# A change to a kernel

A Trainium2 kernel in raw Bass. Each change is traced through the code before it is run; then its result is given, and at the end why.

## The inputs

From the reference program:

~~~python
kernel_name = 'mk_cond_resid_d2_seqx_r4_3362b5'
~~~

The reference program's inputs, by name, type and shape:

~~~text
x: float32 [32, 64, 1024]
itok_B_8_3872: int32 [32]
itok_B_3_7: int32 [32]
L0_cond_log_dt: float32 [64]
L0_cond_C: float32 [64, 64, 2]
L0_cond_log_A_real: float32 [64, 64]
L0_cond_A_imag: float32 [64, 64]
L0_cond_D: float32 [64]
L1_cond_weight: float32 [8, 1024, 1024]
~~~

## The kernel

This version passes the check below. Parts that the changes do not touch are left out, as marked.

~~~python
import math
from contextlib import ExitStack
import concourse.bass as bass
from concourse import mybir
class Chain:
    def __init__(self, engine, semaphore):
# ... lines 7 to 24 stand in the diff
    GH = 8
    NG = H // GH
    NPAIR = GH // 2
    S = 32
    KROW = L + P
    Q = 4
    CQ = NB // Q
    SLOTS = (B + NA) // 2
    SURE = B // 2
    POS = 2 * (SLOTS + 1)
    FIELDS = 8
# ... lines 36 to 41 stand in the diff
    PI_BELOW = 3.141592
    LOG2E = 1.0 / math.log(2.0)
    LN2_HI = 0.693359375
    LN2_LO = math.log(2.0) - LN2_HI
    ctx = ExitStack()
    with ctx:
        def sem(name):
            return ctx.enter_context(nc.semaphore(name))
        def tile(where, name, shape, dt=f32):
            return where.enter_context(nc.sbuf_tensor(name, shape, dt))
        z = tile(ctx, "z", [P, H, COL])
        z_group = z[:, :, :].rearrange("p (g h) n -> p g (h n)", g=NG)
        z_pair = z[:, :, :].rearrange("p (k e) n -> p k e n", e=2)
        z_hcb = z[:, :, :].rearrange("p h (c b) -> p c h b", c=NB)
# ... lines 56 to 61 left out
            x_rev = tile(early, "x_rev", [P, 2, GH * COL])
        w_lo = tile(ctx, "w_lo", [P, NB, L], f32r)
        with ExitStack() as early:
            mag = tile(early, "mag", [P, 2, H, S])
            phase = tile(early, "phase", [P, 2, GH, S])
            turns = tile(early, "turns", [P, 2, GH, S], i32)
            sine = tile(early, "sine", [P, 2, GH, S])
            factor = tile(early, "factor", [P, 2, GH, S])
            swapped = tile(early, "swapped", [P, GH, S])
# ... lines 71 to 83 stand in the diff
        taken = [0]
# ... lines 85 to 93 stand in the diff
        scale2 = small_tile(2 * H, i32)
# ... lines 95 to 131 stand in the diff
        below = ctl_tile(B)
        same = ctl_tile(B)
        rank = ctl_tile(1)
        iota_a = ctl_tile(NA)
        is_a = ctl_tile(NA * B)
        count = ctl_tile(NA)
        pairs_i = ctl_tile(NA, i32)
        less = ctl_tile(NA)
        before = ctl_tile(1)
        pos = ctl_tile(1)
        iota_pos = ctl_tile(POS)
        match = ctl_tile(POS)
        values = ctl_tile(3)
        row = ctl_tile(7 * POS)[0:1, :].rearrange("p (f n) -> p f n", f=7)
        banks = [ctx.enter_context(nc.psum_tensor(f"bank{i}", [P, 512], f32)) for i in range(6)]
        conv_ps = banks[0:NPAIR]
        k_ps = banks[4]
        table_ps = banks[5]
        slot_ps = [[banks[0], banks[1]], [banks[2], banks[3]]]
# ... lines 151 to 158 stand in the diff
        dre_ready = sem("dre_ready")
        e_ready = sem("e_ready")
        mag_ready = sem("mag_ready")
# ... lines 162 to 168 stand in the diff
        factor_ready, swap_ready = sem("factor_ready"), sem("swap_ready")
        left_ready = sem("left_ready")
        skip_ready = sem("skip_ready")
        k_made, k_out = sem("k_made"), sem("k_out")
        k_stored = sem("k_stored")
        zeros_ready, zeros_stored = sem("zeros_ready"), sem("zeros_stored")
# ... lines 175 to 181 stand in the diff
        w_used = sem("w_used")
        z_hi_ready, z_lo_ready = sem("z_hi_ready"), sem("z_lo_ready")
        out_act, out_dve = sem("out_act"), sem("out_dve")
        stored = [sem("stored0"), sem("stored1")]
        all_stored = sem("all_stored")
        NCONST = 16
        block = ctx.enter_context(nc.Block())
        def field(engine, s, f, top):
            return engine.value_load(table[0:1, bass.ds(s * FIELDS + f, 1)], min_val=0, max_val=top)
        def slot_loop(engine, body):
# ... lines 192 to 196 left out
            with engine.Fori(SURE // 2, SLOTS // 2) as t:
                for par in range(2):
                    active = field(engine, 2 * t + par, F_ACTIVE, 1)
                    with engine.If(active == 1):
                        body(2 * t + par, par, t)
        def last_slot(engine, body):
            but_two = engine.value_load(table[0:1, SLOTS * FIELDS + F_NUMBER:SLOTS * FIELDS + F_NUMBER + 1],
                                  min_val=SURE - 2, max_val=SLOTS - 2)
            odd = field(engine, SLOTS, F_ODD, 1)
            with engine.If(odd == 1):
                body(but_two, 0)
            with engine.Else():
# ... lines 209 to 228 stand in the diff
                    sp.wait_ge(x_in_sem, 16 * g)
                if not (isinstance(g, int) and g < 2):
                    sp.wait_ge(conv_done, (g - 1) * NPAIR)
                sp.dma_start(x_rev[:, bass.ds(g % 2, 1), :].rearrange("p o n -> p (o n)"),
                             x_rev_in[bass.ds(g, 1)].rearrange("o p n -> (o p) n")).then_inc(x_rev_in_sem, 16)
                sp.dma_start(z_group[:, bass.ds(g, 1), :].rearrange("p o n -> p (o n)"),
# ... lines 235 to 271 stand in the diff
                        sp.sem_inc(raw_in[q], 16)
            def store_slot(s, par):
                b0 = field(sp, s, F_B0, B - 1)
                b1 = field(sp, s, F_B1, B - 1)
                two = field(sp, s, F_TWO, 1)
                sp.wait_ge(out_act, s + 1)
                sp.wait_ge(out_dve, s + 1)
                sp.dma_start(out[bass.ds(b0, 1)].rearrange("o h n -> (o h) n"),
                             o_tile[0:H, par, :]).then_inc(stored[par], 16)
                sp.dma_start(out[bass.ds(b1, 1)].rearrange("o h n -> (o h) n"),
                             o_tile[H:P, par, :], cond=two == 1).then_inc(stored[par], 16)
# ... lines 283 to 295 left out
        def _(pool):
            chain = Chain(pool, pool_step)
# ... lines 298 to 315 left out
            chain.link(nc.gpsimd.memset(corner, 1.0))
            chain.link(nc.gpsimd.affine_select(out=corner, in_=corner, compare_op=ALU.is_equal, fill=0.0,
                                               base=0, pattern=[[1, S]], channel_multiplier=S))
            chain.link(nc.gpsimd.memset(below, 1.0))
            chain.link(nc.gpsimd.affine_select(out=below, in_=below, compare_op=ALU.is_gt, fill=0.0,
                                               base=0, pattern=[[-1, B]], channel_multiplier=1))
            chain.link(nc.gpsimd.memset(ident[:, :], 1.0))
            chain.link(nc.gpsimd.affine_select(out=ident[:, :], in_=ident[:, :], compare_op=ALU.is_equal, fill=0.0,
# ... lines 324 to 335 stand in the diff
                chain.turn(base + PER * g)
                pool.wait_ge(factor_ready, g + 1)
                if not (isinstance(g, int) and g == 0):
                    pool.wait_ge(k_made, g)
                chain.link(nc.gpsimd.tensor_tensor(left[:, :, :], factor[:, 0, :, :],
                                                   alpha[:, bass.ds(g * GH, GH)].unsqueeze(2).to_broadcast([P, GH, S]),
                                                   ALU.mult))
                pool.wait_ge(swap_ready, 2 * (g + 1))
                chain.link(nc.gpsimd.tensor_tensor(swapped[:, :, :], swapped[:, :, :],
                                                   beta[:, bass.ds(g * GH, GH)].unsqueeze(2).to_broadcast([P, GH, S]),
                                                   ALU.mult))
                nc.gpsimd.tensor_tensor(left[:, :, :], left[:, :, :], swapped[:, :, :], ALU.add).then_inc(left_ready, 1)
                if not (isinstance(g, int) and g == 0):
# ... lines 349 to 357 stand in the diff
                                            z_pair[:, bass.ds(n, 1)].rearrange("p o e n -> p (o e n)"),
                                            mid[:, k % 2, :, :].rearrange("p e n -> p (e n)"), ALU.add).then_inc(added, 1)
            left_factor(0)
            left_factor(1)
            with pool.Fori(0, NG - 2) as g:
                left_factor(g + 2)
                add_masked(g)
            add_masked(NG - 2)
            def add_identity(s):
                for q in range(Q):
                    pool.wait_ge(raw_in[q], 16 * (s + 1))
                    for c in range(CQ * q, CQ * (q + 1)):
# ... lines 370 to 376 stand in the diff
                    add_identity(s)
                with pool.Else():
                    pool.wait_ge(diag_ready, NB * s)
                    pool.sem_inc(diag_ready, NB)
            pool.wait_ge(table_ready, 1)
            with pool.Fori(1, SLOTS) as s:
# ... lines 383 to 415 stand in the diff
                    if not (isinstance(s, int) and s == 0):
                        act.wait_ge(w_used, Q * (s - 1) + q + 1)
# ... lines 418 to 431 stand in the diff
                    act.wait_ge(stored[par], 32 * t)
                nc.scalar.copy(o_tile[:, par, 0:HALF], slot_ps[par][0][:, :]).then_inc(out_act, 1)
            def slot(s, par, t):
                gather_high(s, par)
                first = field(act, s, F_FIRST, 1)
                with act.If(first == 1):
                    split_high(s)
                with act.Else():
                    act.wait_ge(w_hi_ready, Q * s)
                    act.sem_inc(w_hi_ready, Q)
                finish(s - 1, 1 - par, t - 1 + par)
            def finish_last(m, par):
                act.wait_ge(w_used, Q * (m + 2))
                act.wait_ge(stored[par], 16 * (m + (1 - par)))
# ... lines 446 to 453 stand in the diff
        def _(dve):
            v = nc.vector
            chain = Chain(dve, dve_step)
            link = chain.link
            steps = Chain(dve, angle_step)
            def expm1_parts(x, n):
                k, r, e = kint[:, 0:n], rest[:, 0:n], expm[:, 0:n]
                link(v.tensor_scalar(x, x, -87.0, 88.0, ALU.max, ALU.min))
                link(v.tensor_scalar(k, x, LOG2E, None, ALU.mult))
                link(v.scalar_tensor_tensor(r, k, -LN2_HI, x, ALU.mult, ALU.add))
                link(v.scalar_tensor_tensor(r, k, -LN2_LO, r, ALU.mult, ALU.add))
                link(v.tensor_scalar(e, r, 1.0 / math.factorial(7), None, ALU.mult))
                for d in range(6, 0, -1):
                    link(v.scalar_tensor_tensor(e, e, 1.0 / math.factorial(d), r, ALU.add, ALU.mult))
                link(v.tensor_scalar(scale2[:, 0:n], k, 127.0, float(1 << 23), ALU.add, ALU.mult))
            def reduce_angle(r, k, x, quarters, limits, last, link=link):
                if quarters is None:
                    link(v.tensor_scalar(k, x, INV_2PI, None, ALU.mult))
                else:
                    link(v.tensor_scalar(k, x, INV_2PI, quarters, ALU.mult, ALU.add))
                link(v.scalar_tensor_tensor(x, k, -TWO_PI_HI, x, ALU.mult, ALU.add))
# ... lines 475 to 488 stand in the diff
                if not (isinstance(g, int) and g == 0):
                    dve.wait_ge(sine_ready, g)
                steps.link(v.tensor_tensor(phase[:, :, :, :],
                                     phase_dim[:, bass.ds(g * GH, GH)].unsqueeze(1).unsqueeze(3).to_broadcast([P, 2, GH, S]),
                                     power.rearrange("p (e s) -> p e s", e=2).unsqueeze(2).to_broadcast([P, 2, GH, S]),
                                     ALU.mult))
                flat = [a[:, :, :, :].rearrange("p e h s -> p (e h s)") for a in (phase, turns, phase)]
# ... lines 496 to 502 stand in the diff
                                ALU.mult).then_inc(factor_ready, 1)
            def k_rows_out(g):
                dve.wait_ge(k_made, g + 1)
                dve.wait_ge(skip_ready, g + 1)
                if not (isinstance(g, int) and g == 0):
                    dve.wait_ge(k_stored, 16 * g)
                v.tensor_tensor(k_tile[:, :, :].rearrange("a h b -> a (h b)"), k_ps[0:S, 0:GH * S],
                                k_skip[:, :, :].rearrange("a h b -> a (h b)"), ALU.add).then_inc(k_out, 1)
            def mask_pair(g, k):
                n = g * NPAIR + k
                dve.wait_ge(conv_done, n + 1)
                if not (isinstance(n, int) and n < 2):
                    dve.wait_ge(added, n - 1)
                v.tensor_tensor(mid[:, k % 2, :, :], conv_ps[k][:, :].rearrange("p (e n) -> p e n", e=2),
# ... lines 517 to 547 stand in the diff
            link(v.tensor_scalar(same, ids[:, 0:B], own, None, ALU.is_equal))
            link(v.tensor_tensor(same, same, below, ALU.mult))
            link(v.reduce_sum(rank, same, AX))
            is_a3 = is_a.rearrange("p (a b) -> p a b", a=NA)
            link(v.tensor_tensor(is_a3, ids[:, 0:B].unsqueeze(1).to_broadcast([B, NA, B]),
                                 iota_a.unsqueeze(2).to_broadcast([B, NA, B]), ALU.is_equal))
            link(v.reduce_sum(count, is_a3, AX))
            link(v.tensor_scalar(pairs_i, count, 0.5, 0.25, ALU.mult, ALU.add))
            link(v.tensor_scalar(less, iota_a, own, None, ALU.is_lt))
            link(v.tensor_tensor(less, less, pairs_i, ALU.mult))
            link(v.reduce_sum(before, less, AX))
# ... lines 559 to 568 stand in the diff
            link(v_mask)
            dve.wait_ge(table_rows, 1)
            link(v.tensor_copy(row[0:1, 0:3, :], table_ps[0:1, 0:3 * POS].rearrange("p (f n) -> p f n", f=3)))
            there, batch, adapter = (row[0:1, f, :].rearrange("p (s j) -> p j s", j=2) for f in range(3))
# ... lines 573 to 582 left out
            link(v.tensor_copy(out_t[:, F_B0, :], batch[:, 0, :]))
            link(v.tensor_tensor(out_t[:, F_B1, :], batch[:, 1, :], fill, ALU.add))
            link(v.tensor_tensor(out_t[:, F_FIRST, :], change, there[:, 0, :], ALU.mult))
            link(v.tensor_copy(out_t[:, F_ADAPTER, :], adapter[:, 0, :]))
            link(v.tensor_copy(out_t[:, F_TWO, :], there[:, 1, :]))
            link(v.tensor_copy(out_t[:, F_ACTIVE, :], there[:, 0, :]))
            link(v.tensor_scalar(out_t[:, F_NUMBER, ns - 1:ns], number, -2.0, None, ALU.add))
            link(v.tensor_scalar(out_t[:, F_ODD, ns - 1:ns], number, 0.5, -0.25, ALU.mult, ALU.add))
# ... lines 591 to 597 stand in the diff
                mask_pair(g, 0)
                factors(g + 2)
                mask_pair(g, 1)
                mask_pair(g, 2)
                k_rows_out(g + 2)
                mask_pair(g, 3)
            turn(0)
            with dve.Fori(1, NG - 2) as g:
                turn(g)
            for k in range(NPAIR):
                mask_pair(NG - 2, k)
            def split_low(s, q):
                dve.wait_ge(w_hi_ready, Q * s + q + 1)
# ... lines 611 to 626 stand in the diff
                    dve.wait_ge(stored[par], 32 * t)
                v.tensor_copy(o_tile[:, par, HALF:L], slot_ps[par][1][:, :]).then_inc(out_dve, 1)
            def slot(s, par, t):
                gather_low(s, par)
                first = field(dve, s, F_FIRST, 1)
                with dve.If(first == 1):
                    for q in range(Q):
                        split_low(s, q)
                with dve.Else():
                    dve.wait_ge(w_lo_ready, Q * s)
                    dve.sem_inc(w_lo_ready, Q)
                finish(s - 1, 1 - par, t - 1 + par)
            def finish_last(m, par):
# ... lines 640 to 646 stand in the diff
        def _(pe):
            mm = nc.tensor.matmul
            def k_rows_made(g):
                pe.wait_ge(left_ready, g + 1)
                if not (isinstance(g, int) and g == 0):
                    pe.wait_ge(k_out, g)
                for i in range(GH):
                    last = mm(k_ps[0:S, i * S:(i + 1) * S], left[:, i, :], factor[:, 1, i, :], start=True, stop=True)
                last.then_inc(k_made, 1)
            def convolve(g, k):
                pe.wait_ge(strip_in[k], 16 * (g + 1))
                if k == 0:
                    pe.wait_ge(x_rev_in_sem, 16 * (g + 1))
                if not (isinstance(g, int) and g == 0):
                    pe.wait_ge(masked, (g - 1) * NPAIR + k + 1)
                for e in range(2):
                    for d in range(NB):
                        col = (2 * k + e) * COL
                        last = mm(conv_ps[k][:, e * COL + d * B:(e + 1) * COL],
                                  strips[:, k, e, d * P:(d + 1) * P],
# ... lines 667 to 679 stand in the diff
                k_rows_made(g + 2)
                convolve(g, 3)
            turn(0)
            with pe.Fori(1, NG - 2) as g:
                turn(g)
            for g in (NG - 2, NG - 1):
                for k in range(NPAIR):
                    convolve(g, k)
            def slot(s, par, t):
                pe.wait_ge(z_lo_ready, 2 * (s + 1))
# ... lines 690 to 692 left out
                for q in range(Q):
                    pe.wait_ge(w_lo_ready, Q * s + q + 1)
                    for c in range(CQ * q, CQ * (q + 1)):
                        for left_, right in ((z_hi, w_hi), (z_hi, w_lo), (z_lo, w_hi)):
                            for half in range(2):
                                last = mm(slot_ps[par][half][:, :], left_[:, par, c, :],
                                          right[:, c, half * HALF:(half + 1) * HALF],
                                          start=(c == 0 and left_ is z_hi and right is w_hi),
# ... lines 701 to 706 stand in the diff
    import numpy as np
    import concourse.bacc as bacc
    from concourse import mybir as mb
    from concourse.bass_utils import run_bass_kernel_spmd
    x = np.asarray(inputs["x"])
# ... lines 712 to 730 stand in the diff
    nc = bacc.Bacc("TRN2", target_bir_lowering=False, num_devices=1)
    args = [nc.dram_tensor(f"in_{k}", v.shape, mb.dt.from_np(v.dtype), kind="ExternalInput").ap() for k, v in arrays.items()]
    out = nc.dram_tensor("out", (B, H, L), mb.dt.float32, kind="ExternalOutput").ap()
    ssm_conv_then_adapter_kernel(nc, *args, out)
    return run_bass_kernel_spmd(nc, [{f"in_{k}": v for k, v in arrays.items()}], core_ids=[0]).results[0]["out"]
~~~

## The check

Each version is built for the chip and then run in the instruction-level simulator with its race detector on. The run must end, and the outputs must be finite and agree with the reference within bounds. A version can fail by a data race, a semaphore race, a deadlock, NaN or inf, wrong values, a read of memory that it has not written, or a refusal by the build. The simulator fills memory that was never written with NaN and refuses most reads of bytes that still belong to an earlier tile.

## Change 1, to the kernel above

~~~diff
--- before.py
+++ after.py
@@ -7,18 +7,20 @@
         self.engine, self.semaphore, self.base, self.n = engine, semaphore, 0, 0
     def turn(self, base):
         self.base, self.n = base, 0
-    def link(self, instruction):
+    def mark(self, instruction):
         self.n += 1
         instruction.then_inc(self.semaphore, 1)
+    def link(self, instruction):
+        self.mark(instruction)
         self.engine.wait_ge(self.semaphore, self.base + self.n)
-def ssm_conv_then_adapter_kernel(nc, x_in, x_rev_in, ids_in, lens_in, log_dt_in, log_a_in, a_imag_in, c_in, d_in, w_in, out):
+def ssm_conv_then_adapter_kernel(nc, x_in, x_rev_in, control_in, params_in, w_in, out):
     f32, f32r, i32 = mybir.dt.float32, mybir.dt.float32r, mybir.dt.int32
     ALU = mybir.AluOpType
     ACT = mybir.ActivationFunctionType
     AX = mybir.AxisListType.X
     P = 128
     B, H, L = out.shape
-    N = a_imag_in.shape[0]
+    N = P // 2
     NA = w_in.shape[0]
     NB = L // P
     COL = NB * B
@@ -36,6 +38,7 @@
     F_B0, F_B1, F_FIRST, F_ADAPTER, F_TWO, F_ACTIVE, F_NUMBER, F_ODD = range(FIELDS)
     PEEL = 4
     HALF = L // 2
+    MAG_PARTS = ((0, 2 * GH), (2 * GH, H - 2 * GH))
     INV_2PI = 1.0 / (2.0 * math.pi)
     TWO_PI_HI = 6.28125
     TWO_PI_LO = 2.0 * math.pi - TWO_PI_HI
@@ -71,13 +74,12 @@
             left = tile(early, "left", [P, GH, S])
             k_tile = tile(early, "k_tile", [S, GH, S])
             k_skip = tile(early, "k_skip", [S, GH, S])
-            ctl = tile(early, "ctl", [B, 1024])
+            ctl = tile(early, "ctl", [P, 1024])
         w_raw = tile(ctx, "w_raw", [P, NB, L])
-        w_diag = w_raw[:, :, :].rearrange("p c n -> p (c n)")
         with ExitStack() as early:
             strips = tile(early, "strips", [P, NPAIR, 2, L])
             mid = tile(early, "mid", [P, 2, 2, COL])
-            small = tile(early, "small", [P, 36 * H])
+            small = tile(early, "small", [P, 38 * H])
         z_hi = tile(ctx, "z_hi", [P, 2, NB, P], f32r)
         z_lo = tile(ctx, "z_lo", [P, 2, NB, P], f32r)
         o_tile = tile(ctx, "o_tile", [P, 2, L])
@@ -85,9 +87,13 @@
         def small_tile(n, dt=f32, parts=P):
             v = small[0:parts, taken[0]:taken[0] + n]
             taken[0] += n
-            assert taken[0] <= 36 * H
+            assert taken[0] <= 38 * H
             return v if dt == f32 else v.bitcast(dt)
-        exponent = small_tile(2 * H)
+        params = small_tile(6 * H)
+        exponent = params[:, 0:2 * H]
+        a_im, c_ri = params[:, 2 * H:3 * H], params[:, 3 * H:5 * H]
+        c_re, c_im = c_ri[:, 0:H], c_ri[:, H:2 * H]
+        d_row = params[0:S, 5 * H:6 * H]
         kint = small_tile(2 * H, i32)
         rest = small_tile(2 * H)
         expm = small_tile(2 * H)
@@ -95,37 +101,36 @@
         scale2f = scale2.bitcast(f32)
         expd = small_tile(2 * H)
         dt_, ea = expd[:, 0:H], expd[:, H:2 * H]
-        a_im = small_tile(H)
-        c_ri = small_tile(2 * H)
-        c_re, c_im = c_ri[:, 0:H], c_ri[:, H:2 * H]
         dre = small_tile(H)
+        dre_clamped = small_tile(H)
         ang2 = small_tile(2 * H)
         dim = ang2[:, 0:H]
         phase_dim = small_tile(H)
+        angle2 = small_tile(2 * H)
         sin2 = small_tile(2 * H)
-        e_re = small_tile(H)
-        e_im = small_tile(H)
-        n_re = small_tile(H)
-        n_im = small_tile(H)
-        tmp_a = small_tile(H)
-        tmp_b = small_tile(H)
+        e_ri = small_tile(2 * H)
+        c_over_a = ang2
+        signed = c_ri
+        turned = small_tile(2 * H)
+        product = small_tile(2 * H)
+        crossed = small_tile(2 * H)
+        inverse = small_tile(H)
         alpha = small_tile(H)
         beta = small_tile(H)
-        d_row = small_tile(H, parts=S)
         power = small_tile(2 * S)
         cols = small_tile(5)
         quarter, halfpi, sign, lowest, highest = (cols[:, i:i + 1] for i in range(5))
         corner = small_tile(S, parts=S)
         t_iota = small_tile(NB)
-        lens_i = small_tile(B, i32)
-        lens = small_tile(B)
         at = [0]
-        def ctl_tile(n, dt=f32):
-            v = ctl[:, at[0]:at[0] + n]
+        def ctl_tile(n, dt=f32, parts=B):
+            v = ctl[0:parts, at[0]:at[0] + n]
             at[0] += n
             assert at[0] <= 1024
             return v if dt == f32 else v.bitcast(dt)
-        ids_i = ctl_tile(B + 1, i32)
+        control = ctl_tile(2 * B + 1, i32, P)
+        lens_i, ids_i = control[:, 0:B], control[0:B, B:2 * B + 1]
+        lens = ctl_tile(B, parts=P)
         ids = ctl_tile(B + 1)
         wrap = ctl_tile(B + 1)
         own = ids[:, B:B + 1]
@@ -151,8 +156,8 @@
         k_dram = nc.dram_tensor("k_padded", [H, KROW], f32, kind="Internal")
         k_strips = bass.AP(tensor=k_dram, offset=1, ap=[[2 * KROW, H // 2], [1, P], [KROW, 2], [1, L]])
         k_rows = k_dram[:, P:KROW].rearrange("(g h) (a b) -> g a h b", g=NG, a=S)
-        params_in = sem("params_in")
-        control_in = sem("control_in")
+        params_loaded = sem("params_loaded")
+        control_loaded = sem("control_loaded")
         x_in_sem, x_rev_in_sem = sem("x_loaded"), sem("x_rev_loaded")
         consts = sem("consts")
         dve_step, pool_step = sem("dve_step"), sem("pool_step")
@@ -162,7 +167,7 @@
         angles2 = sem("angles2")
         sin2_ready = sem("sin2_ready")
         coef_ready = sem("coef_ready")
-        ctl_ready, slots_placed = sem("ctl_ready"), sem("slots_placed")
+        slots_placed = sem("slots_placed")
         table_rows, table_ready = sem("table_rows"), sem("table_ready")
         angle_step = sem("angle_step")
         angle_ready, sine_ready = sem("angle_ready"), sem("sine_ready")
@@ -175,7 +180,8 @@
         strip_in = [sem(f"strip_in{k}") for k in range(NPAIR)]
         conv_done = sem("conv_done")
         masked = sem("masked")
-        added = sem("added")
+        added, added_last = sem("added"), sem("added_last")
+        early_hi_ready, early_lo_ready = sem("early_hi_ready"), sem("early_lo_ready")
         raw_in = [sem(f"raw_in{q}") for q in range(Q)]
         diag_ready = sem("diag_ready")
         w_hi_ready, w_lo_ready = sem("w_hi_ready"), sem("w_lo_ready")
@@ -209,20 +215,8 @@
                 body(but_two, 1)
         @block.sync
         def _(sp):
-            both = lambda ap: [(0, ap), (N, ap)]
-            for lo, src in both(a_imag_in):
-                sp.dma_start(a_im[lo:lo + N, :], src).then_inc(params_in, 16)
-            for lo, src in both(log_a_in):
-                sp.dma_start(exponent[lo:lo + N, H:2 * H], src).then_inc(params_in, 16)
-            sp.dma_start(exponent[:, 0:H], log_dt_in.to_broadcast([P, H])).then_inc(params_in, 16)
-            for e in range(2):
-                for lo, src in both(c_in[e]):
-                    sp.dma_start(c_ri[lo:lo + N, e * H:(e + 1) * H], src).then_inc(params_in, 16)
-            sp.dma_start(d_row, d_in.to_broadcast([S, H])).then_inc(params_in, 16)
-            sp.dma_start(lens_i, lens_in.to_broadcast([P, B])).then_inc(control_in, 16)
-            sp.dma_start(ids_i[:, 0:B], ids_in.to_broadcast([B, B])).then_inc(control_in, 16)
-            with nc.allow_non_contiguous_dma(reason="one id per partition"):
-                sp.dma_start(ids_i[:, B:B + 1], ids_in.rearrange("a b -> b a")).then_inc(control_in, 16)
+            sp.dma_start(params, params_in).then_inc(params_loaded, 16)
+            sp.dma_start(control, control_in).then_inc(control_loaded, 16)
             def load_x(g):
                 if not (isinstance(g, int) and g == 0):
                     sp.wait_ge(x_rev_in_sem, 16 * g)
@@ -235,37 +229,39 @@
                              x_in[bass.ds(g, 1)].rearrange("o p n -> (o p) n")).then_inc(x_in_sem, 16)
             load_x(0)
             load_x(1)
-            def load_strips(g):
+            def load_strips(g, k):
+                if not (isinstance(g, int) and g == 0):
+                    sp.wait_ge(conv_done, (g - 1) * NPAIR + k + 1)
+                sp.dma_start(strips[:, k, :, :],
+                             k_strips[bass.ds(g * NPAIR + k, 1)].rearrange("o j e m -> (o j) e m")
+                             ).then_inc(strip_in[k], 16)
+            def load_weights(s, adapter, q):
+                if not (isinstance(s, int) and s == 0):
+                    sp.wait_ge(w_lo_ready, Q * (s - 1) + q + 1)
+                sp.dma_start(w_raw[:, CQ * q:CQ * (q + 1), :].rearrange("p c n -> p (c n)"),
+                             w_in[bass.ds(adapter, 1), q].rearrange("o p n -> (o p) n")
+                             ).then_inc(raw_in[q], 16)
+            def strips_of_group(g):
                 sp.wait_ge(k_stored, 16 * (g + 1))
                 for k in range(NPAIR):
-                    if not (isinstance(g, int) and g == 0):
-                        sp.wait_ge(conv_done, (g - 1) * NPAIR + k + 1)
-                    sp.dma_start(strips[:, k, :, :],
-                                 k_strips[bass.ds(g * NPAIR + k, 1)].rearrange("o j e m -> (o j) e m")
-                                 ).then_inc(strip_in[k], 16)
-            def load_weights(s, adapter):
-                for q in range(Q):
-                    if isinstance(s, int) and s == 0:
-                        pass
-                    else:
-                        sp.wait_ge(w_lo_ready, Q * (s - 1) + q + 1)
-                    sp.dma_start(w_raw[:, CQ * q:CQ * (q + 1), :].rearrange("p c n -> p (c n)"),
-                                 w_in[bass.ds(adapter, 1), q].rearrange("o p n -> (o p) n")
-                                 ).then_inc(raw_in[q], 16)
+                    load_strips(g, k)
             sp.wait_ge(zeros_stored, 16)
-            load_strips(0)
+            strips_of_group(0)
             with sp.Fori(1, NG - 1) as g:
-                load_strips(g)
+                strips_of_group(g)
                 load_x(g + 1)
             sp.wait_ge(k_stored, 16 * NG)
             sp.wait_ge(table_ready, 1)
-            load_weights(0, field(sp, 0, F_ADAPTER, NA - 1))
-            load_strips(NG - 1)
+            first_adapter = field(sp, 0, F_ADAPTER, NA - 1)
+            for k in range(NPAIR):
+                load_strips(NG - 1, k)
+                load_weights(0, first_adapter, k)
             def weights_ahead(s):
                 first = field(sp, s, F_FIRST, 1)
                 adapter = field(sp, s, F_ADAPTER, NA - 1)
                 with sp.If(first == 1):
-                    load_weights(s, adapter)
+                    for q in range(Q):
+                        load_weights(s, adapter, q)
                 with sp.Else():
                     for q in range(Q):
                         sp.wait_ge(raw_in[q], 16 * s)
@@ -324,12 +320,13 @@
                                                base=0, pattern=[[-1, P]], channel_multiplier=1))
             constant.link(nc.gpsimd.memset(values[:, 0:1], 1.0))
             pool.wait_ge(dre_ready, 1)
-            for e in range(2):
-                nc.gpsimd.tensor_tensor(mag[:, e, :, :], dre.unsqueeze(2).to_broadcast([P, H, S]),
-                                        power[:, e * S:(e + 1) * S].unsqueeze(1).to_broadcast([P, H, S]),
+            for h, n in MAG_PARTS:
+                nc.gpsimd.tensor_tensor(mag[:, :, h:h + n, :],
+                                        dre[:, h:h + n].unsqueeze(1).unsqueeze(3).to_broadcast([P, 2, n, S]),
+                                        power.rearrange("p (e s) -> p e s", e=2).unsqueeze(2).to_broadcast([P, 2, n, S]),
                                         ALU.mult).then_inc(e_ready, 1)
-            pool.wait_ge(params_in, 16 * 10)
-            pool.wait_ge(coef_ready, 1)
+            pool.wait_ge(params_loaded, 16)
+            pool.wait_ge(coef_ready, 2)
             base = chain.n
             PER = 2
             def left_factor(g):
@@ -349,9 +346,9 @@
                     pool.wait_ge(k_out, g)
                 nc.gpsimd.tensor_tensor(k_skip[:, :, :], d_row[:, bass.ds(g * GH, GH)].unsqueeze(2).to_broadcast([S, GH, S]),
                                         corner.unsqueeze(1).to_broadcast([S, GH, S]), ALU.mult).then_inc(skip_ready, 1)
-            def add_masked(g):
+            def add_masked(g, pairs=NPAIR):
                 pool.wait_ge(x_in_sem, 16 * (g + 1))
-                for k in range(NPAIR):
+                for k in range(pairs):
                     n = g * NPAIR + k
                     pool.wait_ge(masked, n + 1)
                     nc.gpsimd.tensor_tensor(z_pair[:, bass.ds(n, 1)].rearrange("p o e n -> p (o e n)"),
@@ -370,7 +367,7 @@
                         nc.gpsimd.tensor_tensor(w_raw[:, c, c * P:(c + 1) * P], w_raw[:, c, c * P:(c + 1) * P],
                                                 ident[:, :], ALU.add).then_inc(diag_ready, 1)
             add_identity(0)
-            add_masked(NG - 1)
+            add_masked(NG - 1, NPAIR - 1)
             def slot(s):
                 first = field(pool, s, F_FIRST, 1)
                 with pool.If(first == 1):
@@ -383,33 +380,43 @@
                 slot(s)
         @block.scalar
         def _(act):
-            for e in range(2):
-                act.wait_ge(e_ready, e + 1)
-                nc.scalar.activation(mag[:, e, :, :].rearrange("p h s -> p (h s)"),
-                                     mag[:, e, :, :].rearrange("p h s -> p (h s)"), ACT.Exp).then_inc(mag_ready, 1)
+            def magnitudes(part):
+                act.wait_ge(e_ready, part + 1)
+                h, n = MAG_PARTS[part]
+                nc.scalar.activation(mag[:, :, h:h + n, :], mag[:, :, h:h + n, :], ACT.Exp).then_inc(mag_ready, 1)
+            magnitudes(0)
             act.wait_ge(angles2, 1)
-            nc.scalar.activation(sin2, rest, ACT.Sin).then_inc(sin2_ready, 1)
-            def trig(g):
+            nc.scalar.activation(sin2, angle2, ACT.Sin).then_inc(sin2_ready, 1)
+            def sines(g):
                 act.wait_ge(angle_ready, g + 1)
                 if not (isinstance(g, int) and g == 0):
                     act.wait_ge(factor_ready, g)
                 nc.scalar.activation(sine[:, :, :, :].rearrange("p e h s -> p (e h s)"),
                                      phase[:, :, :, :].rearrange("p e h s -> p (e h s)"),
                                      ACT.Sin, bias=halfpi).then_inc(sine_ready, 1)
+            def exchange(g):
                 act.wait_ge(factor_ready, g + 1)
                 if not (isinstance(g, int) and g == 0):
                     act.wait_ge(left_ready, g)
                 nc.scalar.copy(swapped[0:N, :, :], factor[N:P, 0, :, :]).then_inc(swap_ready, 1)
                 nc.scalar.copy(swapped[N:P, :, :], factor[0:N, 0, :, :]).then_inc(swap_ready, 1)
+            def store_k(g):
                 act.wait_ge(k_out, g + 1)
                 act.dma_start(k_rows[g] if isinstance(g, int) else k_rows[bass.ds(g, 1)].rearrange("o a h b -> (o a) h b"),
                               k_tile[:, :, :]).then_inc(k_stored, 16)
+            sines(0)
             act.wait_ge(zeros_ready, 1)
             act.dma_start(k_dram[:, 0:P], mid[0:H, 0, 0, 0:P]).then_inc(zeros_stored, 16)
-            trig(0)
-            trig(1)
+            exchange(0)
+            sines(1)
+            store_k(0)
+            exchange(1)
+            magnitudes(1)
+            store_k(1)
             with act.Fori(2, NG) as g:
-                trig(g)
+                sines(g)
+                exchange(g)
+                store_k(g)
             def split_high(s):
                 for q in range(Q):
                     act.wait_ge(diag_ready, NB * s + CQ * (q + 1))
@@ -418,14 +425,16 @@
                     cs = slice(CQ * q, CQ * (q + 1))
                     nc.scalar.copy(w_hi[:, cs, :].rearrange("p c n -> p (c n)"),
                                    w_raw[:, cs, :].rearrange("p c n -> p (c n)")).then_inc(w_hi_ready, 1)
+            def high_parts(b, par, channels, done):
+                for j in range(2):
+                    nc.scalar.copy(z_hi[:, par, :, j * H + channels.start:j * H + channels.stop],
+                                   z_hcb[:, :, channels, bass.ds(b[j], 1)].rearrange("p c h o -> p c (h o)")
+                                   ).then_inc(done, 1)
             def gather_high(s, par):
                 b = [field(act, s, f, B - 1) for f in (F_B0, F_B1)]
                 if not (isinstance(s, int) and s < 2):
                     act.wait_ge(w_used, Q * (s - 1))
-                for j in range(2):
-                    nc.scalar.copy(z_hi[:, par, :, j * H:(j + 1) * H],
-                                   z_hcb[:, :, :, bass.ds(b[j], 1)].rearrange("p c h o -> p c (h o)")
-                                   ).then_inc(z_hi_ready, 1)
+                high_parts(b, par, slice(0, H), z_hi_ready)
             def finish(s, par, t):
                 act.wait_ge(w_used, Q * (s + 1))
                 if not (isinstance(t, int) and t == 0):
@@ -446,8 +455,13 @@
                 nc.scalar.copy(o_tile[:, par, 0:HALF], slot_ps[par][0][:, :]).then_inc(out_act, 1)
             split_high(0)
             act.wait_ge(table_ready, 1)
-            act.wait_ge(added, NG * NPAIR)
-            gather_high(0, 0)
+            first_slot = [field(act, 0, f, B - 1) for f in (F_B0, F_B1)]
+            act.wait_ge(added, (NG - 1) * NPAIR)
+            act.wait_ge(conv_done, (NG - 1) * NPAIR + 2)
+            high_parts(first_slot, 0, slice(0, H - GH), early_hi_ready)
+            act.wait_ge(added, NG * NPAIR - 1)
+            act.wait_ge(added_last, 1)
+            high_parts(first_slot, 0, slice(H - GH, H), z_hi_ready)
             slot_loop(act, slot)
             last_slot(act, finish_last)
         @block.vector
@@ -475,14 +489,14 @@
                 link(v.scalar_tensor_tensor(r, k, -TWO_PI_LO, x, ALU.mult, ALU.add))
                 last(v.tensor_scalar(r, r, *limits, ALU.max, ALU.min))
             v.memset(mid[0:H, 0, 0, 0:P], 0.0).then_inc(zeros_ready, 1)
-            dve.wait_ge(params_in, 16 * 10)
+            dve.wait_ge(params_loaded, 16)
             expm1_parts(exponent, 2 * H)
             link(v.scalar_tensor_tensor(expd, expm, 1.0, scale2f, ALU.add, ALU.mult))
             v.scalar_tensor_tensor(dre, ea, -1.0, dt_, ALU.mult, ALU.mult).then_inc(dre_ready, 1)
             link(v.tensor_tensor(dim, a_im, dt_, ALU.mult))
-            link(v.tensor_copy(phase_dim, dim))
+            chain.mark(v.tensor_copy(phase_dim, dim))
             link(v.tensor_scalar(ang2[:, H:2 * H], dim, 0.5, None, ALU.mult))
-            reduce_angle(rest, kint, ang2, None, (-PI_BELOW, PI_BELOW), lambda i: i.then_inc(angles2, 1))
+            reduce_angle(angle2, kint, ang2, None, (-PI_BELOW, PI_BELOW), lambda i: i.then_inc(angles2, 1))
             dve.wait_ge(consts, NCONST + 1)
             def angles(g):
                 steps.turn(4 * g)
@@ -496,7 +510,7 @@
                 reduce_angle(*flat, quarter, (lowest, highest), lambda i: i.then_inc(angle_ready, 1), steps.link)
             def factors(g):
                 dve.wait_ge(sine_ready, g + 1)
-                dve.wait_ge(mag_ready, 2)
+                dve.wait_ge(mag_ready, 1 if isinstance(g, int) and g < 2 else 2)
                 if not (isinstance(g, int) and g == 0):
                     dve.wait_ge(k_made, g)
                 v.tensor_tensor(factor[:, :, :, :], sine[:, :, :, :], mag[:, :, bass.ds(g * GH, GH), :],
@@ -517,31 +531,43 @@
                                 mask[:, :, :].rearrange("p c b -> p (c b)").unsqueeze(1).to_broadcast([P, 2, COL]),
                                 ALU.mult).then_inc(masked, 1)
             angles(0)
-            dve.wait_ge(sin2_ready, 1)
-            link(v.tensor_copy(tmp_a, dre))
-            expm1_parts(tmp_a, H)
+            def halves(t):
+                return t.rearrange("p (e h) -> p e h", e=2)
+            def both(t):
+                return t.unsqueeze(1).to_broadcast([P, 2, H])
+            c_ri2, product2, crossed2 = (halves(t) for t in (c_ri, product, crossed))
+            chain.mark(v.tensor_scalar(dre_clamped, dre, 1.0, None, ALU.mult))
+            chain.mark(v.tensor_tensor(product[:, 0:H], ea, ea, ALU.mult))
+            link(v.tensor_tensor(product[:, H:2 * H], a_im, a_im, ALU.mult))
+            link(v.tensor_tensor(inverse, product[:, 0:H], product[:, H:2 * H], ALU.add))
+            link(v.reciprocal(inverse, inverse))
+            chain.mark(v.tensor_tensor(product2, c_ri2, both(ea), ALU.mult))
+            link(v.tensor_tensor(crossed2, c_ri2, both(a_im), ALU.mult))
+            chain.mark(v.tensor_tensor(c_over_a[:, 0:H], crossed[:, H:2 * H], product[:, 0:H], ALU.subtract))
+            link(v.tensor_tensor(c_over_a[:, H:2 * H], crossed[:, 0:H], product[:, H:2 * H], ALU.add))
+            link(v.tensor_tensor(halves(c_over_a), halves(c_over_a), both(inverse), ALU.mult))
+            chain.mark(v.tensor_scalar(signed, c_over_a, sign, None, ALU.mult))
+            chain.mark(v.tensor_scalar(turned[:, 0:H], c_over_a[:, H:2 * H], -2.0, None, ALU.mult))
+            chain.mark(v.tensor_scalar(turned[:, H:2 * H], c_over_a[:, 0:H], -2.0, None, ALU.mult))
+            expm1_parts(dre_clamped, H)
             e, sc = expm[:, 0:H], scale2f[:, 0:H]
             link(v.tensor_tensor(e, e, sc, ALU.mult))
             link(v.scalar_tensor_tensor(e, sc, -1.0, e, ALU.add, ALU.add))
+            dve.wait_ge(sin2_ready, 1)
             half_sin, full_sin = sin2[:, H:2 * H], sin2[:, 0:H]
-            link(v.scalar_tensor_tensor(tmp_a, half_sin, -2.0, half_sin, ALU.mult, ALU.mult))
-            link(v.scalar_tensor_tensor(tmp_a, e, 1.0, tmp_a, ALU.add, ALU.mult))
-            link(v.tensor_tensor(e_re, e, tmp_a, ALU.add))
-            link(v.scalar_tensor_tensor(e_im, e, 1.0, full_sin, ALU.add, ALU.mult))
-            def cross(out_, a, b, c, d, op):
-                link(v.tensor_tensor(tmp_a, a, b, ALU.mult))
-                link(v.tensor_tensor(tmp_b, c, d, ALU.mult))
-                link(v.tensor_tensor(out_, tmp_a, tmp_b, op))
-            cross(n_re, c_re, e_re, c_im, e_im, ALU.subtract)
-            cross(n_im, c_re, e_im, c_im, e_re, ALU.add)
-            cross(e, ea, ea, a_im, a_im, ALU.add)
-            link(v.reciprocal(e, e))
-            cross(alpha, n_im, a_im, n_re, ea, ALU.subtract)
-            link(v.tensor_tensor(alpha, alpha, e, ALU.mult))
-            link(v.tensor_scalar(alpha, alpha, sign, None, ALU.mult))
-            cross(beta, n_im, ea, n_re, a_im, ALU.add)
-            v.scalar_tensor_tensor(beta, beta, 2.0, e, ALU.mult, ALU.mult).then_inc(coef_ready, 1)
-            dve.wait_ge(control_in, 16 * 3)
+            chain.mark(v.scalar_tensor_tensor(e_ri[:, H:2 * H], e, 1.0, full_sin, ALU.add, ALU.mult))
+            link(v.scalar_tensor_tensor(product[:, 0:H], half_sin, -2.0, half_sin, ALU.mult, ALU.mult))
+            link(v.scalar_tensor_tensor(product[:, 0:H], e, 1.0, product[:, 0:H], ALU.add, ALU.mult))
+            link(v.tensor_tensor(e_ri[:, 0:H], e, product[:, 0:H], ALU.add))
+            chain.mark(v.tensor_tensor(product, e_ri, signed, ALU.mult))
+            link(v.tensor_tensor(crossed, e_ri, turned, ALU.mult))
+            v.tensor_tensor(alpha, product[:, 0:H], product[:, H:2 * H], ALU.subtract).then_inc(coef_ready, 1)
+            v.tensor_tensor(beta, crossed[:, 0:H], crossed[:, H:2 * H], ALU.add).then_inc(coef_ready, 1)
+            factors(0)
+            angles(1)
+            k_rows_out(0)
+            factors(1)
+            dve.wait_ge(control_loaded, 16)
             link(v.tensor_scalar(wrap, ids_i, 0.0, float(NA), ALU.is_lt, ALU.mult))
             link(v.tensor_tensor(ids, ids_i, wrap, ALU.add))
             link(v.tensor_scalar(ids, ids, 0.0, NA - 1.0, ALU.max, ALU.min))
@@ -559,10 +585,7 @@
             link(v.scalar_tensor_tensor(pos, before, 2.0, rank, ALU.mult, ALU.add))
             link(v.tensor_scalar(match, iota_pos, pos, None, ALU.is_equal))
             v.tensor_copy(values[:, 2:3], own).then_inc(slots_placed, 1)
-            factors(0)
-            angles(1)
-            k_rows_out(0)
-            factors(1)
+            k_rows_out(1)
             link(v.tensor_copy(lens, lens_i))
             v_mask = v.tensor_tensor(mask[:, :, :], lens.unsqueeze(1).to_broadcast([P, NB, B]),
                                      t_iota.unsqueeze(2).to_broadcast([P, NB, B]), ALU.is_gt)
@@ -591,7 +614,6 @@
             link(v.tensor_copy(odd, out_t[:, F_ODD, ns - 1:ns]))
             link(v.scalar_tensor_tensor(out_t[:, F_ODD, ns - 1:ns], odd, -2.0, number, ALU.mult, ALU.add))
             v.memset(table[0:1, 6:7], 0).then_inc(table_ready, 1)
-            k_rows_out(1)
             dve.wait_ge(zeros_stored, 16)
             def turn(g):
                 angles(g + 2)
@@ -611,16 +633,20 @@
                 cs = slice(CQ * q, CQ * (q + 1))
                 v.tensor_tensor(w_lo[:, cs, :], w_raw[:, cs, :], w_hi[:, cs, :].bitcast(f32),
                                 ALU.subtract).then_inc(w_lo_ready, 1)
-            for k in range(NPAIR):
+            for k in range(NPAIR - 1):
                 mask_pair(NG - 1, k)
                 split_low(0, k)
+            split_low(0, NPAIR - 1)
+            def low_parts(b, par, channels, done):
+                for j in range(2):
+                    v.tensor_tensor(z_lo[:, par, :, j * H + channels.start:j * H + channels.stop],
+                                    z_hcb[:, :, channels, bass.ds(b[j], 1)].rearrange("p c h o -> p c (h o)"),
+                                    z_hi[:, par, :, j * H + channels.start:j * H + channels.stop].bitcast(f32),
+                                    ALU.subtract).then_inc(done, 1)
             def gather_low(s, par):
                 b = [field(dve, s, f, B - 1) for f in (F_B0, F_B1)]
                 dve.wait_ge(z_hi_ready, 2 * (s + 1))
-                for j in range(2):
-                    v.tensor_tensor(z_lo[:, par, :, j * H:(j + 1) * H],
-                                    z_hcb[:, :, :, bass.ds(b[j], 1)].rearrange("p c h o -> p c (h o)"),
-                                    z_hi[:, par, :, j * H:(j + 1) * H].bitcast(f32), ALU.subtract).then_inc(z_lo_ready, 1)
+                low_parts(b, par, slice(0, H), z_lo_ready)
             def finish(s, par, t):
                 dve.wait_ge(w_used, Q * (s + 1))
                 if not (isinstance(t, int) and t == 0):
@@ -640,7 +666,17 @@
                 dve.wait_ge(w_used, Q * (m + 2))
                 dve.wait_ge(stored[par], 16 * (m + (1 - par)))
                 v.tensor_copy(o_tile[:, par, HALF:L], slot_ps[par][1][:, :]).then_inc(out_dve, 1)
-            gather_low(0, 0)
+            first_slot = [field(dve, 0, f, B - 1) for f in (F_B0, F_B1)]
+            dve.wait_ge(early_hi_ready, 2)
+            low_parts(first_slot, 0, slice(0, H - GH), early_lo_ready)
+            mask_pair(NG - 1, NPAIR - 1)
+            dve.wait_ge(masked, NG * NPAIR)
+            dve.wait_ge(x_in_sem, 16 * NG)
+            last_pair = z_pair[:, H // 2 - 1, :, :].rearrange("p e n -> p (e n)")
+            v.tensor_tensor(last_pair, last_pair, mid[:, (NPAIR - 1) % 2, :, :].rearrange("p e n -> p (e n)"),
+                            ALU.add).then_inc(added_last, 1)
+            dve.wait_ge(z_hi_ready, 2)
+            low_parts(first_slot, 0, slice(H - GH, H), z_lo_ready)
             slot_loop(dve, slot)
             last_slot(dve, finish_last)
         @block.tensor
@@ -667,13 +703,13 @@
                                   x_rev[:, bass.ds(g % 2, 1), col:col + (NB - d) * B].rearrange("p o n -> p (o n)"),
                                   start=(d == 0), stop=(d == NB - 1))
                 last.then_inc(conv_done, 1)
+            k_rows_made(0)
+            k_rows_made(1)
             pe.wait_ge(consts, NCONST + 1)
             pe.wait_ge(slots_placed, 1)
             for f in range(3):
                 last = mm(table_ps[0:1, f * POS:(f + 1) * POS], values[:, f:f + 1], match, start=True, stop=True)
             last.then_inc(table_rows, 1)
-            k_rows_made(0)
-            k_rows_made(1)
             def turn(g):
                 for k in range(3):
                     convolve(g, k)
@@ -701,6 +737,7 @@
                                           stop=(c == NB - 1 and left_ is z_lo))
                     last.then_inc(w_used, 1)
             pe.wait_ge(masked, NG * NPAIR)
+            pe.wait_ge(early_lo_ready, 2)
             slot(0, 0, 0)
             slot_loop(pe, slot)
 def kernel(**inputs):
@@ -712,19 +749,17 @@
     B, H, L = x.shape
     P, GH, Q = 128, 8, 4
     NB = L // P
-    log_a = np.asarray(inputs["L0_cond_log_A_real"]).T
+    ids, lens = np.asarray(inputs["itok_B_3_7"]), np.asarray(inputs["itok_B_8_3872"])
+    log_dt, log_a, a_imag, c, d = (np.asarray(inputs["L0_cond_" + name])
+                                   for name in ("log_dt", "log_A_real", "A_imag", "C", "D"))
     w = np.asarray(inputs["L1_cond_weight"])
     NA = w.shape[0]
     arrays = {
         "x": x.reshape(B, H // GH, GH, NB, P).transpose(1, 4, 2, 3, 0).reshape(H // GH, P, GH * NB * B),
         "x_rev": x.reshape(B, H // GH, GH, NB, P)[..., ::-1].transpose(1, 4, 2, 3, 0).reshape(H // GH, P, GH * NB * B),
-        "ids": np.asarray(inputs["itok_B_3_7"])[None, :],
-        "lens": np.asarray(inputs["itok_B_8_3872"])[None, :],
-        "log_dt": np.asarray(inputs["L0_cond_log_dt"])[None, :],
-        "log_a": log_a,
-        "a_imag": np.asarray(inputs["L0_cond_A_imag"]).T,
-        "c": np.asarray(inputs["L0_cond_C"]).transpose(2, 1, 0),
-        "d": np.asarray(inputs["L0_cond_D"])[None, :],
+        "control": np.concatenate([np.tile(lens, (P, 1)), np.tile(ids, (P, 1)), np.tile(ids, P // B)[:, None]], 1),
+        "params": np.concatenate([np.tile(log_dt, (P, 1)), *(np.tile(m.T, (2, 1)) for m in (log_a, a_imag, c[..., 0], c[..., 1])),
+                                  np.tile(d, (P, 1))], 1),
         "w": w.reshape(NA, L, Q, NB // Q, P).transpose(0, 2, 4, 3, 1).reshape(NA, Q, P, NB // Q * L),
     }
     arrays = {k: np.ascontiguousarray(v) for k, v in arrays.items()}
~~~

### Trace

1. Hunks in order.
- `Chain` gains `mark`, an increment without a wait. The signature takes `control_in` and `params_in`, with `N = P // 2`.
- `MAG_PARTS` is added. `ctl` becomes [P, 1024], `w_diag` goes, and `small` grows to 38·H.
- `small`: `params` (6H) holds exponent, a_im, c_ri and d_row. New names are `dre_clamped`, `angle2`, `e_ri`, `turned`, `product`, `crossed` and `inverse`; `c_over_a` aliases `ang2` and `signed` aliases `c_ri`.
- `ctl`: `control` of 2B+1 columns on P partitions, plus `lens`.
- Semaphores: `params_loaded`, `control_loaded`, `added_last`, `early_hi_ready`, `early_lo_ready`.
- SP: two parameter DMAs; strips and weights of the last group interleave.
- Pool: `mag` in two channel parts, `coef_ready` 2, last pair no longer added.
- ACT: `magnitudes`, `sines`, `exchange` and `store_k` are split and reordered; `z_hi` is gathered in two parts.
- DVE: coefficient algebra rewritten; `factors(0)`, `factors(1)` and the `k_rows_out` calls move; the last pair is added here; `z_lo` comes in two parts.
- PE: `k_rows_made(0)` and `(1)` precede the table matmuls; a wait on `early_lo_ready`.
- Host: packed `control` and `params`.

2. Shapes. `conv_ps[k]` of 512 columns splits into 2·COL, so COL = 256. `k_rows` splits L by S = 32 into 32 × 32, so L = 1024, NB = 8, B = 32. `z_hi` has P columns for two batches, so H = 64, NG = 8, NPAIR = 4.

3. Does `small` hold its pieces? params 6H; kint, rest, expm, scale2 and expd 10H; dre, dre_clamped, ang2, phase_dim, angle2 and sin2 9H; e_ri, turned, product, crossed, inverse, alpha and beta 11H. That is 36H = 2304. Then power 64, cols 5, corner 32 and t_iota 8 give 2413, against 38·64 = 2432. The assertion holds. The pool grows 512 bytes per partition. The complete SBUF total cannot be formed, because lines 56 to 61 are left out. `ctl` at 1024 columns costs the same bytes per partition whatever its partition count.

4. Is the packed data in the order read? The host order is log_dt, log_a, a_imag, c0, c1, d. `exponent` is columns 0 to 2H, `a_im` 2H to 3H, `c_ri` 3H to 5H, `d_row` 5H to 6H on S rows. They match. `m.T` tiled twice gives 128 rows, as the removed `both` copies did. In `control`, lens fill columns 0 to 31, ids 32 to 63, and column 64 holds ids[p mod 32]; `control[0:B, B:2 * B + 1]` reads exactly that. The readers wait `params_loaded` 16 and `control_loaded` 16, one DMA each, so the full count means landed.

5. Can the reordered start deadlock? ACT `sines(0)` needs angle_ready 1, from `angles(0)`. DVE waits sin2_ready 1, set before `sines(0)`. `factors(0)` needs sine_ready 1 and mag_ready 1, from `magnitudes(0)`, which covers channels 0 to 15, all that groups 0 and 1 read. `exchange(0)` gives swap_ready 2; Pool gives left_ready 1; PE `k_rows_made(0)` gives k_made 1; `k_rows_out(0)` gives k_out 1; `store_k(0)` follows. `factors(1)` needs sine_ready 2, from `sines(1)`, which sits before `store_k(0)`. `k_rows_out(1)` comes after slots_placed, and PE has made k rows 1 before waiting slots_placed. `factors(2)` waits mag_ready 2; `magnitudes(1)` precedes `store_k(1)`. No cycle.

6. Is `dre` safe for `dre_clamped`? Its writer increments only dre_ready, which DVE never waits. Several DVE instructions, with waits on their own increments, lie between. The Trainium skill's Vector page measured that one intervening DVE op removes the stale read. The value is sound.

7. Do aliases keep their data? `c_over_a` overwrites `ang2`. The last reads of `ang2` are the `link`ed steps of `reduce_angle`, and phase_dim holds the dim copy. `signed` overwrites `c_ri` after product2 and crossed2 have read it: the `link` on crossed2 waits for a count including the marked product2. `product` is reused after linked readers; the mark that writes `signed` and the two on `turned` are covered by the first link in `expm1_parts`. `rest` is free, since ACT now reads `angle2`. Ordering closes here.

8. Does the new algebra give the old alpha? Let er, ei be e_re, e_im; cr, ci the C parts; a the value of `ea`; m that of `a_im`. The old code: n_re = cr·er − ci·ei, n_im = cr·ei + ci·er, alpha = sign·(n_im·m − n_re·a)/(a² + m²). Expanded: er·(ci·m − cr·a) + ei·(cr·m + ci·a). Name the brackets X and Y: old alpha = sign·inv·(er·X + ei·Y).
New: `c_over_a[:, 0:H], crossed[:, H:2 * H], product[:, 0:H], ALU.subtract` is ci·m − cr·a = X. `c_over_a[:, H:2 * H], crossed[:, 0:H], product[:, H:2 * H], ALU.add` is cr·m + ci·a = Y. After `inverse` and `sign`, `v.tensor_tensor(alpha, product[:, 0:H], product[:, H:2 * H], ALU.subtract)` gives sign·inv·(er·X − ei·Y). The second term has the opposite sign.

9. Does beta agree, or does another sign compensate? Old beta = 2·inv·(n_im·a + n_re·m) = 2·inv·(er·Y − ei·X). New: `turned[:, 0:H]` = −2·Y·inv, `turned[:, H:2 * H]` = −2·X·inv, and their add gives −2·inv·(er·Y + ei·X). The er·Y term is inverted. Both formulas would equal the old ones only if the second half of `c_over_a` were −Y, the true imaginary part of C divided by (−a + i·m). Nothing negates it: `inverse` is the reciprocal of a positive sum, and `e_ri[:, H:2 * H]` is (e+1)·full_sin, as e_im was. A flipped ei would repair alpha yet leave beta negated. `left_factor` and `exchange` use alpha and beta with the old signs.

10. Numbers: with a = 1, m = 1, cr = 1, ci = 0, X = −1, Y = 1, inv = 0.5. For er = −0.1, ei = 0.1, old alpha is sign·0.5·(0.1 + 0.1) = 0.1·sign, new 0.5·(0.1 − 0.1) = 0. Old beta is −0.1 + 0.1 = 0; new is −(−0.1 − 0.1) = 0.2. The convolution kernel is changed by its own size, finite throughout.

11. The tail. `z_hi` takes 8 KiB where strips pair 0 lay and `z_lo` where pair 1 lay, given stack reuse; `act.wait_ge(conv_done, (NG - 1) * NPAIR + 2)` = 30 covers both, and DVE gets it through early_hi_ready 2. Early channels 0 to 55 need added 28, which is waited. The last pair, channels 62 and 63, is added by DVE after masked 32 and x_in 128, then added_last 1 precedes the ACT gather. `split_low(0, 3)` now runs without conv_done 32. Whether `x_rev` lies under that quarter of `w_lo` depends on lines left out, so that possible race stays open.

12. Weighing. The sign of the second half of `c_over_a` is certain on every schedule and reaches every output through alpha and beta. The possible `w_lo` overlap rests on unseen lines and ranks lower. The forecast is finite but wrong values.

Verdict before the run: it gives wrong values (chance of passing: 3 in 100).

### Result

The version failed with a data race.

~~~text
RaceCondition: Single-core race (core 0)
WRITE(w_lo) without proper synchronization with prior op READ(x_rev) which is PE instruction #564, but this WRITE is only synchronized with PE instructions through #563.
Prior Instruction I-3831 :  PE Matmult wait:S[masked]>=28 out=[dt.float32@bank3_set:[[512, 128], [1, 256]]] in=[dt.float32@x_rev_set+3584:[[4096, 128], [1, 256]], dt.float32@strips_set+6144:[[8192, 128], [1, 128]]] start_tensor_calc=True stop_tensor_calc=False tile_size=(128, 128) tile_position=(0, 0) 
Current Instruction I-2746 : DVE TensorTensor wait:S[w_hi_ready]>=4 out=[dt.float32r@w_lo_set+6144:[[8192, 128], [1, 2048]]] in=[dt.float32@w_raw_set+6144:[[8192, 128], [1, 2048]], dt.float32@w_hi_set+6144:[[8192, 128], [1, 2048]]] op=AluOpType.subtract  update:S[w_lo_ready]++1
~~~

## Trying a fix

Step 11 left this open: `split_low(0, NPAIR - 1)`, the DVE write at `w_lo_set+6144`, meets the `convolve(7, 3)` read at `x_rev_set+3584`, PE #564; it needs `conv_done` 32, which `mask_pair` waits. The patch also mends the signs of `alpha` and `beta`, from steps 8 and 9.

~~~diff
--- before.py
+++ after.py
@@ -548,5 +548,5 @@
             link(v.tensor_tensor(halves(c_over_a), halves(c_over_a), both(inverse), ALU.mult))
             chain.mark(v.tensor_scalar(signed, c_over_a, sign, None, ALU.mult))
-            chain.mark(v.tensor_scalar(turned[:, 0:H], c_over_a[:, H:2 * H], -2.0, None, ALU.mult))
+            chain.mark(v.tensor_scalar(turned[:, 0:H], c_over_a[:, H:2 * H], 2.0, None, ALU.mult))
             chain.mark(v.tensor_scalar(turned[:, H:2 * H], c_over_a[:, 0:H], -2.0, None, ALU.mult))
             expm1_parts(dre_clamped, H)
@@ -562,5 +562,5 @@
             chain.mark(v.tensor_tensor(product, e_ri, signed, ALU.mult))
             link(v.tensor_tensor(crossed, e_ri, turned, ALU.mult))
-            v.tensor_tensor(alpha, product[:, 0:H], product[:, H:2 * H], ALU.subtract).then_inc(coef_ready, 1)
+            v.tensor_tensor(alpha, product[:, 0:H], product[:, H:2 * H], ALU.add).then_inc(coef_ready, 1)
             v.tensor_tensor(beta, crossed[:, 0:H], crossed[:, H:2 * H], ALU.add).then_inc(coef_ready, 1)
             factors(0)
@@ -637,5 +637,4 @@
                 mask_pair(NG - 1, k)
                 split_low(0, k)
-            split_low(0, NPAIR - 1)
             def low_parts(b, par, channels, done):
                 for j in range(2):
@@ -676,4 +675,5 @@
             v.tensor_tensor(last_pair, last_pair, mid[:, (NPAIR - 1) % 2, :, :].rearrange("p e n -> p (e n)"),
                             ALU.add).then_inc(added_last, 1)
+            split_low(0, NPAIR - 1)
             dve.wait_ge(z_hi_ready, 2)
             low_parts(first_slot, 0, slice(H - GH, H), z_lo_ready)
~~~

`mask_pair(7, 3)` waits `conv_done` 32 before the moved `split_low`, so every `x_rev` read is finished. `w_lo_ready` still reaches 4 before the slot loop, and the early gather never needs the last quarter. With X and Y of step 8, `alpha` becomes er·X + ei·Y and `beta` 2·(er·Y − ei·X), each with its old factors. No count or space changes. The remaining risk is another overlap that rests on left-out tiles. Chance of passing: 84 in 100.

The patched version passed the check.

The run confirms the four edits together: the race report is gone and the outputs are within bounds. It proves neither sign edit alone, and the patched version was not run on a chip. The patch cures the fault. It gives up the early write of the fourth `w_lo` quarter, which now also stands behind the waits for `early_hi_ready` 2 and `x_in_sem` 128, beyond the needed `conv_done` 32.

## Why change 1 failed

The rule that decides the case comes from the message and the code: a write into a tile that reuses freed bytes must be ordered after the last reads and writes of the earlier tile on those bytes; here that is a read. Before the change, the fourth quarter was protected by a neighbour's wait, since its `split_low` followed `mask_pair(NG - 1, 3)`. The call's own wait, w_hi_ready 4, adds no later convolution.

A chip is exposed too (not run). The Trainium skill's architecture page calls unsynced concurrent access to one memory a real hazard, and an early write corrupts the last pair's convolution.

The trace in hindsight. Step 11 reached the place and called the overlap open; step 12 then ranked it below the sign. The base of `x_rev` is not printed, but the order before the change narrows it. There, quarters 0, 1 and 2 of `w_lo` are written after conv_done 29, 30 and 31, while `convolve(7, 3)` may still read the last 2 KiB of `x_rev`. Since that version passes, those bytes cannot lie under these quarters. As `x_rev` is closed just before `w_lo` is opened, the fourth quarter was the likely place.

The algebra of steps 8 to 10 holds, but step 9 is wrong to say that `exchange` uses alpha and beta: it only copies `factor` into `swapped`, and `left_factor` alone reads them. The flipped sign is a second fault by that algebra. Wrong values from it were not seen in a run, since the race stopped the check and the patched version mends both at once. Step 12's order was the error: on the printed waits this race, too, is unordered on every schedule. The other sums, 2413 of 2432 included, recount correctly.

To carry over. When a call is moved ahead of a neighbour that held a wait, check whether its accesses still follow everything that wait ordered before them, the last uses of reused bytes included. If the base address is unseen, use which quarters the passing order already left unguarded to place the overlap.
